# A change to a kernel

A Trainium2 kernel in raw Bass. Each change is traced through the code before it is run; then its result is given, and at the end why.

## The inputs

From the reference program:

~~~python
kernel_name = 'mk_xattn_ffn_d2_seqx_r4_c04e23'
~~~

The reference program's inputs, by name, type and shape:

~~~text
x: float32 [1, 2048, 256]
ctx_512: float32 [1, 1601, 128]
L0_xattn_Wq: float32 [256, 256]
L0_xattn_bq: float32 [256]
L0_xattn_Wk: float32 [128, 256]
L0_xattn_bk: float32 [256]
L0_xattn_Wv: float32 [128, 256]
L0_xattn_bv: float32 [256]
L0_xattn_Wo: float32 [256, 256]
L0_xattn_bo: float32 [256]
L0_ffn_r1_w: float32 [128, 262]
L0_ffn_r1_b: float32 [128]
L0_ffn_r2_w: float32 [32, 128]
L0_ffn_w_up: float32 [32, 1024, 256]
L0_ffn_w_down: float32 [32, 256, 512]
L0_ffn_a_up: float32 [16, 256, 256]
L0_ffn_a_down: float32 [16, 256, 128]
L1_xattn_ln1_g: float32 [256]
L1_xattn_ln1_b: float32 [256]
L1_xattn_ln2_g: float32 [256]
L1_xattn_ln2_b: float32 [256]
L1_xattn_a1_wq: float32 [16, 256, 32]
L1_xattn_a1_wk: float32 [16, 256, 32]
L1_xattn_a1_wv: float32 [16, 256, 32]
L1_xattn_a1_li1_w: float32 [512, 256]
L1_xattn_a1_li1_b: float32 [256]
L1_xattn_a1_lnx_g: float32 [256]
L1_xattn_a1_lnx_b: float32 [256]
L1_xattn_a1_lny_g: float32 [256]
L1_xattn_a1_lny_b: float32 [256]
L1_xattn_a1_ln3_g: float32 [256]
L1_xattn_a1_ln3_b: float32 [256]
L1_xattn_a1_li2_w: float32 [256, 1024]
L1_xattn_a1_li2_b: float32 [1024]
L1_xattn_a1_li3_w: float32 [1024, 256]
L1_xattn_a1_li3_b: float32 [256]
L1_xattn_a2_wq: float32 [16, 256, 32]
L1_xattn_a2_wk: float32 [16, 128, 32]
L1_xattn_a2_wv: float32 [16, 128, 32]
L1_xattn_a2_li1_w: float32 [512, 256]
L1_xattn_a2_li1_b: float32 [256]
L1_xattn_a2_lnx_g: float32 [256]
L1_xattn_a2_lnx_b: float32 [256]
L1_xattn_a2_lny_g: float32 [128]
L1_xattn_a2_lny_b: float32 [128]
L1_xattn_a2_ln3_g: float32 [256]
L1_xattn_a2_ln3_b: float32 [256]
L1_xattn_a2_li2_w: float32 [256, 1024]
L1_xattn_a2_li2_b: float32 [1024]
L1_xattn_a2_li3_w: float32 [1024, 256]
L1_xattn_a2_li3_b: float32 [256]
L1_ffn_gate_w: float32 [16, 256]
L1_ffn_gate_bias: float32 [16]
L1_ffn_gate_proj: float32 [16, 352, 256]
L1_ffn_up_proj: float32 [16, 352, 256]
L1_ffn_down_proj: float32 [16, 256, 352]
L1_ffn_shared_gate_w: float32 [704, 256]
L1_ffn_shared_up_w: float32 [704, 256]
L1_ffn_shared_down_w: float32 [256, 704]
~~~

## The kernel

This version passes the check below. Parts that the changes do not touch are left out, as marked.

~~~python
from collections import deque
from contextlib import ExitStack
import numpy as np
import concourse.bass as bass
from concourse import mybir
F32 = mybir.dt.float32
F16 = mybir.dt.float16
U32 = mybir.dt.uint32
ALU = mybir.AluOpType
ACT = mybir.ActivationFunctionType
AX = mybir.AxisListType
P = 128
T = 2048
D = 256
S = 1601
C = 128
NT = T // P
KC = D // P
CH = 512
NCH = T // CH
TPC = CH // P
HEADS = 16
HG = 4
NG = HEADS // HG
SLOT = 32
STACK = 3 * SLOT
# ... lines 27 to 52 left out
FREE_SEMS = deque()
def phase(nc, name):
# ... lines 55 to 60 left out
    def sb(n, shape, dt=F32):
        return ctx.enter_context(nc.sbuf_tensor(f"{name}_{n}", shape, dt))
    def ps(n, shape, dt=F32):
        return ctx.enter_context(nc.psum_tensor(f"{name}_{n}", shape, dt))
    def sem(n):
        sems.append(nc.alloc_semaphore(f"{name}_{n}", FREE_SEMS.popleft()))
        return sems[-1]
    return ctx, sb, ps, sem
def load_constants(nc, a, cols, rows, ident, ones, x_sb):
    ctx, sb, ps, sem = phase(nc, "init")
    with ctx:
# ... lines 72 to 80 left out
        def _(pool):
            pool.memset(ident[:, :], 0.0).then_inc(zeroed, 1)
            pool.memset(ones[:, :], 1.0)
            pool.wait_ge(zeroed, 1)
            pool.affine_select(out=ident[:, :], in_=ident[:, :], compare_op=ALU.not_equal, fill=1.0, base=0,
                               pattern=[[-1, P]], channel_multiplier=1).then_inc(made, 1)
            pool.wait_ge(made, 1)
def layernorm(nc, name, src, dst, rows, width, affine=None, outs=(), ident=None):
    ctx, sb, ps, sem = phase(nc, name)
    n = len(rows)
    nk = width // P
    with ctx:
# ... lines 93 to 97 left out
        tp = ps("tp", [P, 4, CH]) if outs else None
# ... lines 99 to 103 left out
        spans = [(0, len(full), P)] + [(t, t + 1, rows[t]) for t in range(n) if rows[t] < P]
        groups = [(k, t0, min(t0 + TPC, n)) for t0 in range(0, n, TPC) for k in range(nk)]
        @block.vector
        def _(dve):
            dve.memset(eps[:, :], EPS).then_inc(eps_set, 1)
            for t in range(n):
                r = rows[t]
                dve.bn_stats(stats[:r, t, :], src[:r, t, :]).then_inc(stats_done, 1)
# ... lines 112 to 115 left out
            for i, (t0, t1, r) in enumerate(spans):
                dve.wait_ge(std_ready, i + 1)
                dve.reciprocal(rstd[:r, t0:t1], std[:r, t0:t1]).then_inc(rstd_ready, 1)
            dve.wait_ge(rstd_ready, len(spans))
            for t in range(n):
                r = rows[t]
                i = dve.tensor_scalar(dst[:r, t, :], src[:r, t, :], mv[:r, t, 0:1], rstd[:r, t:t + 1],
                                      ALU.subtract, ALU.mult)
                if affine is None:
# ... lines 125 to 127 left out
            if affine is not None:
                for t in range(n):
                    dve.wait_ge(normed, t + 1)
                    dve.tensor_tensor(dst[:, t, :], dst[:, t, :], affine[0], ALU.mult).then_inc(scaled, 1)
                for t in range(n):
                    dve.wait_ge(scaled, t + 1)
                    dve.tensor_tensor(dst[:, t, :], dst[:, t, :], affine[1], ALU.add).then_inc(ready, 1)
        @block.scalar
        def _(act):
            act.wait_ge(eps_set, 1)
            act.wait_ge(var_ready, n)
            for t0, t1, r in spans:
                act.activation(std[:r, t0:t1], mv[:r, t0:t1, 1], ACT.Sqrt, bias=eps[:r, 0:1]).then_inc(std_ready, 1)
            for i, (k, t0, t1) in enumerate(groups if outs else ()):
                w = sum(rows[t0:t1])
                act.wait_ge(turned, i + 1)
                for target, g, b in outs:
                    o = target[:, k, P * t0:P * t0 + w]
                    if g is None:
                        last = act.activation(o, tp[:, i % 4, :w], ACT.Copy)
                    else:
                        last = act.activation(o, tp[:, i % 4, :w], ACT.Identity, bias=b[:, k:k + 1], scale=g[:, k:k + 1])
                last.then_inc(taken, 1)
        if outs:
            @block.tensor
            def _(pe):
                for i, (k, t0, t1) in enumerate(groups):
                    pe.wait_ge(ready, t1)
                    if i >= 4:
                        pe.wait_ge(taken, i - 3)
                    for t in range(t0, t1):
                        r = rows[t]
# ... lines 160 to 166 stand in the diff
    kch = chunks_of(nkeys)
    nmx = 4
    mxw = (nkeys + nmx - 1) // nmx
    mxs = [min(mxw * i, nkeys - mxw) for i in range(nmx)]
# ... lines 171 to 185 stand in the diff
        work = [("q", n + 2)] if n + 2 < NC else []
# ... lines 187 to 194 stand in the diff
        wqs = sb("wqs", [P, NG, nkq, P])
# ... lines 196 to 223 stand in the diff
            eng.wait_ge(stacked[i % NST], MOVES * (i // NST + 1))
        @block.sync
        def _(sp):
            sp.dma_start(wks[:, :, :, :], wk.rearrange("g p k n -> p g k n")).then_inc(w_loaded, 16)
            sp.dma_start(wqs[:, :, :, :], wq.rearrange("g p k n -> p g k n")).then_inc(w_loaded, 16)
            sp.dma_start(wvs[:, :, :, :], wv.rearrange("g p k n -> p g k n")).then_inc(w_loaded, 16)
            for u in order:
                if u[0] in "kq":
                    i = staged[u]
                    sp.wait_ge(split_ready, i + 1)
                    if u[0] == "k":
                        g, (o, w) = u[1], kch[u[2]]
                        if g >= 2:
                            sp.wait_ge(pv_done, nkt * NCH * (g - 1))
                        dst = [ks[SLOT * s:SLOT * s + SLOT, g % 2, j, o:o + w] for s in range(3) for j in range(HG)]
# ... lines 239 to 247 stand in the diff
                        sp.dma_start(d, stage[h:h + SLOT, i % NST, parts[m // HG], :w]).then_inc(stacked[i % NST], 16)
                if u[0] == "turn":
# ... lines 250 to 266 stand in the diff
                pool.wait_ge(part_cleared, n + 1)
                for kt in range(nkt):
                    i = diagonal_of(n, kt)
                    if i is not None:
                        pool.wait_ge(exp_done, 2 * (nkt * n + kt + 1))
                        if TPC * n + i >= 2:
                            before_n, before_kt = (n, kt - 2) if i >= 2 else (n - 1, TPC * ((n - 1) % NCH) + i + 2)
                            pool.wait_ge(pv_done, nkt * before_n + before_kt + 1)
                        pool.tensor_tensor(em[:, kt % 2, :, :], e[:, (nkt * n + kt) % ering, :, P * i:P * i + P],
                                           later[:, :].unsqueeze(1).to_broadcast([P, HG, P]), ALU.mult).then_inc(masked, 1)
                    if kt in shared[n]:
                        m = nshared[n] + shared[n].index(kt)
                        pool.wait_ge(exp_done, 2 * (nkt * n + kt + 1))
                        if m:
                            pool.wait_ge(part_added, m)
                        pool.tensor_tensor(part_sum[:, :, :], part_sum[:, :, :], e[:, (nkt * n + kt) % ering, :, :],
# ... lines 283 to 288 stand in the diff
                    act.wait_ge(sc_ready, 2 * m + half + 1)
                    if m >= ering:
                        act.wait_ge(pv_done, m - ering + 1)
                        n, kt = (m - ering) // nkt, (m - ering) % nkt
                        if kt in shared[n]:
# ... lines 294 to 305 stand in the diff
                    w = kch[u[2]][1] if u[0] == "k" else CH
                    bias = bk if u[0] == "k" else bq
                    bias = bias[:, g:g + 1] if bias is not None else 0.0
                    high, low = (stage[:, m % NST, k, :w] for k in range(2))
                    dve.wait_ge(unit_ready, i + 1)
                    if m >= NST:
                        dve.wait_ge(stacked[m % NST], MOVES * (m // NST))
                    dve.tensor_scalar(high, src[:, :w], bias, None, ALU.add).then_inc(high_ready, 1)
                    dve.wait_ge(high_ready, m + 1)
                    last = dve.scalar_tensor_tensor(out=low, in0=src[:, :w], scalar=bias, in1=high, op0=ALU.add, op1=ALU.subtract)
                    last.then_inc(split_ready, 1)
                    dve.wait_ge(split_ready, m + 1)
                    dve.sem_inc(unit_taken, 1)
                elif u[0] == "v":
                    g, b = u[1:]
                    dve.wait_ge(unit_ready, i + 1)
                    if g >= 2:
                        dve.wait_ge(pv_done, nkt * NCH * (g - 1))
                    ts = range(4 * b, min(4 * b + 4, nkt))
                    whole = [t for t in ts if kt_rows[t] == P]
                    src = src[:, :].rearrange("p (t n) -> p t n", n=P)
                    if whole:
                        last = dve.tensor_copy(v[:, g % 2, whole[0]:whole[-1] + 1, :], src[:, :len(whole), :])
                    for t in ts:
                        r = kt_rows[t]
                        if r < P:
                            last = dve.tensor_copy(v[:r, g % 2, t, :], src[:r, t - 4 * b, :])
                    last.then_inc(unit_taken, 1)
                elif u[0] == "max":
# ... lines 335 to 340 stand in the diff
                    dve.tensor_reduce(row_max[:, :, :], part_max[:, :, :, :], AX.X, ALU.max).then_inc(rowmax_ready, 1)
                    dve.wait_ge(unit_ready, i + 1)
                    if n:
                        dve.wait_ge(negmax_loaded, 16 * HG * n)
# ... lines 345 to 367 stand in the diff
                        last = pe.matmul(dst[:, :w], wks[:, g, k, :], xk[:, k, o:o + w], start=(k == 0), stop=(k == nkk - 1))
                elif u[0] == "q":
                    g, o = u[1] // NCH, CH * (u[1] % NCH)
                    for k in range(nkq):
                        last = pe.matmul(dst[:, :], wqs[:, g, k, :], xq[:, k, o:o + CH], start=(k == 0), stop=(k == nkq - 1))
                elif u[0] == "v":
                    g, b = u[1:]
                    for t in range(4 * b, min(4 * b + 4, nkt)):
                        r = kt_rows[t]
                        o = dst[:r, P * (t - 4 * b):P * (t - 4 * b) + P]
                        for k in range(nkk):
                            last = pe.matmul(o, xk[:, k, P * t:P * t + r], wvs[:, g, k, :], start=(k == 0),
                                             stop=(k == nkk - 1 and bv is None))
                        if bv is not None:
                            last = pe.matmul(o, ones[0:1, :r], bv[0:1, g, :], start=False, stop=True)
# ... lines 383 to 395 stand in the diff
                last.then_inc(unit_ready, 1)
            def score(n, kt, half):
                m = nkt * n + kt
                r = kt_rows[kt]
                if m >= 1:
                    pe.wait_ge(exp_done, 2 * (m - 1) + half + 1)
# ... lines 402 to 408 stand in the diff
                r = kt_rows[kt]
# ... lines 410 to 416 stand in the diff
                diagonal = causal and i < TPC
                if diagonal:
                    pe.wait_ge(masked, TPC * n + i + 1)
                for j in range(HG):
                    h = SLOT * j
                    w = v[:r, n // NCH % 2, kt, h:h + SLOT]
                    stop = kt == nkt - 1
                    if not diagonal:
                        last = pe.matmul(po[h:h + SLOT, :], w, e[:r, m % ering, j, :], start=(kt == first), stop=stop)
                        continue
# ... lines 427 to 438 stand in the diff
                    for j in range(HG):
                        h = SLOT * j
                        pe.matmul(pd[h:h + SLOT, :], ones[:, :SLOT], part_sum[:, j, :], start=False, stop=False)
                for j in range(HG):
                    h = SLOT * j
# ... lines 444 to 479 stand in the diff
        wo = sb("wo", [P, NG, D])
        y = [ps(f"y{i}", [P, D]) for i in range(4)]
        w_loaded, y_ready, summed, biased = sem("w_loaded"), sem("y_ready"), sem("summed"), sem("biased")
        block = ctx.enter_context(nc.Block())
        @block.sync
        def _(sp):
            sp.dma_start(wo[:, :, :], wo_dram).then_inc(w_loaded, 16)
        @block.tensor
        def _(pe):
            pe.wait_ge(w_loaded, 16)
            for t in range(NT):
                if t >= 4:
                    pe.wait_ge(summed, t - 3)
                for g in range(NG):
                    last = pe.matmul(y[t % 4][:, :], ot[:, g, P * t:P * t + P], wo[:, g, :], start=(g == 0), stop=(g == NG - 1))
                last.then_inc(y_ready, 1)
        @block.vector
        def _(dve):
            for t in range(NT):
                dve.wait_ge(y_ready, t + 1)
                dve.tensor_tensor(dst[:, t, :], y[t % 4][:, :], res[:, t, :], ALU.add).then_inc(summed, 1)
        @block.gpsimd
        def _(pool):
            for t in range(NT):
                pool.wait_ge(summed, t + 1)
                pool.tensor_tensor(dst[:, t, :], dst[:, t, :], bias, ALU.add).then_inc(biased, 1)
def gelu_ffn(nc, name, xt, w2_dram, w3_dram, b2, b3, xo, adds, dst):
    ctx, sb, ps, sem = phase(nc, name)
    nj = FF // P
    with ctx:
        w2 = sb("w2", [P, KC, FF])
        w3 = sb("w3", [P, nj, D])
        h = sb("h", [P, 2, nj, CH])
        hp = [ps(f"hp{i}", [P, CH]) for i in range(4)]
        y = [ps(f"y{i}", [P, D]) for i in range(4)]
# ... lines 515 to 522 left out
        def _(pool):
            for i, add in enumerate(adds):
# ... lines 525 to 531 left out
        def _(pe):
            pe.wait_ge(w_loaded, 32)
            def hidden(c, j):
# ... lines 535 to 537 left out
                for k in range(KC):
                    last = pe.matmul(hp[n % 4][:, :], w2[:, k, P * j:P * j + P], xt[:, k, CH * c:CH * c + CH],
                                     start=(k == 0), stop=(k == KC - 1))
                last.then_inc(h_ready, 1)
            def out(t):
                pe.wait_ge(h_done, nj * (t // TPC + 1))
                if t >= 4:
                    pe.wait_ge(summed, t - 3)
                q = P * (t % TPC)
                for j in range(nj):
                    last = pe.matmul(y[t % 4][:, :], h[:, t // TPC % 2, j, q:q + P], w3[:, j, :], start=(j == 0), stop=(j == nj - 1))
                last.then_inc(y_ready, 1)
            for c in range(NCH + 1):
                for i in range(nj):
                    if c < NCH:
                        hidden(c, i)
                    if c >= 1 and i % 2 == 1:
                        out(TPC * (c - 1) + i // 2)
        @block.scalar
        def _(act):
            for n in range(nj * NCH):
                c, j = n // nj, n % nj
                act.wait_ge(h_ready, n + 1)
                if c >= 2 and j == 0:
                    act.wait_ge(y_ready, TPC * (c - 1))
                act.activation(h[:, c % 2, j, :], hp[n % 4][:, :], ACT.Gelu, bias=b2[:, j:j + 1]).then_inc(h_done, 1)
        @block.vector
        def _(dve):
            for t in range(NT):
                dve.wait_ge(y_ready, t + 1)
                dve.wait_ge(based, len(adds) + t + 1)
                dve.tensor_tensor(dst[:, t, :], y[t % 4][:, :], xo[:, t, :], ALU.add).then_inc(summed, 1)
class Chain:
    def __init__(self, engine, sem):
        self.engine, self.sem, self.n = engine, sem, 0
# ... lines 573 to 576 left out
def over(ap, n):
    return ap.unsqueeze(2).to_broadcast([ap.shape[0], ap.shape[1], n])
def router_stats(nc, z, zst, ident):
    ctx, sb, ps, sem = phase(nc, "stats")
    with ctx:
# ... lines 582 to 590 left out
        def _(dve):
# ... lines 592 to 608 left out
            for c in range(NCH):
                dve.wait_ge(turned, c + 1)
                dve.tensor_copy(zst[:NSTAT, CH * c:CH * c + CH], tp[c][:, :]).then_inc(taken, 1)
        @block.scalar
        def _(act):
            act.wait_ge(sums_ready, 1)
            act.activation(f[:, :, 4], sq[:, :], ACT.Sqrt, scale=float(D)).then_inc(roots_ready, 1)
            act.activation(f[:, :, 1], mv[:, :, 1], ACT.Sqrt, scale=D / (D - 1.0)).then_inc(roots_ready, 1)
# ... lines 617 to 624 left out
def router(nc, a, zt, zst, r1b, wc, picks, ident):
    ctx, sb, ps, sem = phase(nc, "router")
    with ctx:
# ... lines 628 to 636 left out
        at = sb("at", [P, NT, 8], U32)
# ... lines 638 to 640 left out
        one = sb("one", [P, NT, E0])
# ... lines 642 to 656 left out
        def _(pe):
# ... lines 658 to 666 left out
            for t in range(NT):
                pe.wait_ge(h_done, t // TPC + 1)
# ... lines 669 to 676 left out
        def _(act):
            for c in range(NCH):
                act.wait_ge(h_ready, c + 1)
                act.activation(h[:, CH * c:CH * c + CH], hp[c % 2][:, :], ACT.Gelu, bias=r1b).then_inc(h_done, 1)
# ... lines 681 to 683 left out
        def _(dve):
# ... lines 685 to 709 left out
            for c in range(NCH):
                dve.wait_ge(turned, c + 1)
                dve.tensor_copy(picks[:, CH * c:CH * c + CH], tp[c][:, :]).then_inc(taken, 1)
def choose(nc, a, picks, z, wc, x_sb, slots, ident):
    ctx, sb, ps, sem = phase(nc, "choose")
    with ctx:
        other = sb("other", [E0, T])
        val = sb("val", [E0, CAP])
        at = sb("at", [E0, CAP], U32)
# ... lines 719 to 730 left out
        def _(dve):
            link = Chain(dve, chain)
            buf = [picks, other]
            for r in range(CAP // 8):
                src, dst = buf[r % 2], buf[(r + 1) % 2]
# ... lines 736 to 744 left out
        def _(pe):
            pe.wait_ge(at_ready, 1)
            pe.transpose(tp[:, :], atf[:, :], ident[:E0, :E0]).then_inc(turned, 1)
def experts(nc, a, slots, x_sb, ident):
    ctx, sb, ps, sem = phase(nc, "experts")
# ... lines 750 to 752 left out
    with ctx:
# ... lines 754 to 840 left out
        def _(dve):
            with dve.Fori(0, NP) as i:
# ... lines 843 to 847 left out
                for s in range(2):
# ... lines 849 to 851 left out
                    dve.scalar_tensor_tensor(out=h[s][:, NJ, :], in0=sg[s][:, NJ, :], scalar=0.05, in1=up[s][:, NJ, :],
                                             op0=ALU.mult, op1=ALU.mult).then_inc(h_done, 1)
                for s in range(2):
                    dve.wait_ge(y_ready, 2 * i + s + 1)
                    dve.wait_ge(added, 32 * i)
                    dve.tensor_scalar(ye[s][:, :], y[s][:, :], we[:, s:s + 1], None, ALU.mult).then_inc(ye_ready, 1)
def gate1(nc, a, xt, gate_bias, cw):
    ctx, sb, ps, sem = phase(nc, "gate1")
    with ctx:
# ... lines 861 to 864 left out
        hi = sb("hi", [P, NT * G1, 2])
        lo = sb("lo", [P, NT * G1, 2])
# ... lines 867 to 870 left out
        at = sb("at", [P, NT, 8], U32)
# ... lines 872 to 898 left out
        def _(dve):
# ... lines 900 to 907 left out
            link(dve.tensor_tensor(lo[:, :, :], four[:, :, 0:2], four[:, :, 2:4], ALU.min))
            dve.tensor_tensor(t1[:, :], hi[:, :, 0], hi[:, :, 1], ALU.min)
            link(dve.tensor_tensor(t2[:, :], lo[:, :, 0], lo[:, :, 1], ALU.max))
            link(dve.tensor_tensor(t1[:, :], t1[:, :], t2[:, :], ALU.max))
            link(dve.tensor_tensor(t2[:, :], hi[:, :, 0], hi[:, :, 1], ALU.max))
# ... lines 913 to 924 left out
            link(dve.tensor_tensor(four, four, over(m4[:, :, :].rearrange("p t g -> p (t g)"), E1 // G1), ALU.mult))
# ... lines 926 to 939 left out
            link(dve.tensor_tensor(sco[:, :, :], sco[:, :, :], m16[0][:, :, :], ALU.mult))
            link(dve.tensor_reduce(tot[:, :], sco[:, :, :], AX.X, ALU.add))
            link(dve.tensor_scalar(tot[:, :], tot[:, :], 1e-20, None, ALU.add))
            link(dve.reciprocal(tot[:, :], tot[:, :]))
            link(dve.tensor_tensor(cw[:, :, :E1], sco[:, :, :], over(tot[:, :], E1), ALU.mult))
def moe(nc, a, xt, cw, x_sb, out):
    ctx, sb, ps, sem = phase(nc, "moe")
    it_rows = tiles_of(EI)
    NI = len(it_rows)
    UP, DN = KC * EI, 2 * KC * EI
    WN = DN + NI * D
    NE = E1 + SH
    NPAIR = NE // 2
    NU = 2 * NCH * NI
    NY = 2 * NT
    PRODUCTS = ((0, 0), (0, 1), (1, 0))
    with ctx:
        w = [sb(f"w{i}", [P, WN]) for i in range(2)]
        wp = [sb(f"wp{i}", [P, 2, WN], F16) for i in range(2)]
        xp = sb("xp", [P, 2, KC, T], F16)
        sg = sb("sg", [P, 2, CH])
        hf = sb("hf", [P, 2, CH])
        h = sb("h", [P, 2, 2, NI, CH], F16)
        gp = [ps(f"gp{i}", [P, CH]) for i in range(2)]
        up = [ps(f"up{i}", [P, CH]) for i in range(2)]
        y = [ps(f"y{i}", [P, D]) for i in range(4)]
# ... lines 966 to 982 left out
        def _(pe):
            def hidden(i, s, c, it):
                n = NI * (NCH * s + c) + it
                r = it_rows[it]
                pe.wait_ge(hf_ready, NU * i + max(n - 1, 0))
                for dst, off in ((gp[n % 2], 0), (up[n % 2], UP)):
                    for k in range(KC):
                        o = off + EI * k + P * it
                        for m, (pw, px) in enumerate(PRODUCTS):
                            last = pe.matmul(dst[:r, :], wp[s][:, pw, o:o + r], xp[:, px, k, CH * c:CH * c + CH],
                                             start=(k == 0 and m == 0), stop=(k == KC - 1 and m == 2))
                last.then_inc(gu_ready, 1)
            def out_tile(i, s, t):
                n = NT * s + t
                c = NCH * s + t // TPC
                pe.wait_ge(h_done, NU * i + NI * (c + 1))
                pe.wait_ge(summed, NY * i + max(n - 3, 0))
                q = P * (t % TPC)
                for it in range(NI):
                    r = it_rows[it]
                    o = DN + D * it
                    for m, (ph, pw) in enumerate(PRODUCTS):
                        last = pe.matmul(y[n % 4][:, :], h[:r, c % 2, ph, it, q:q + P], wp[s][:r, pw, o:o + D],
                                         start=(it == 0 and m == 0), stop=(it == NI - 1 and m == 2))
                last.then_inc(y_ready, 1)
            def pair(i):
                for c in range(2 * NCH + 1):
                    if c % NCH == 0 and c < 2 * NCH:
                        pe.wait_ge(w_split, 2 * i + c // NCH + 1)
                    for it in range(NI):
# ... lines 1013 to 1019 stand in the diff
                pair(i)
        @block.scalar
        def _(act):
            def silu(i, n):
                r = it_rows[n % NI]
                act.wait_ge(gu_ready, NU * i + n + 1)
                act.wait_ge(hf_ready, NU * i + max(n - 1, 0))
                act.activation(sg[:r, n % 2, :], gp[n % 2][:r, :], ACT.Silu).then_inc(silu_done, 1)
            def high(i, n):
                it, c = n % NI, n // NI
                r = it_rows[it]
                act.wait_ge(hf_ready, NU * i + n + 1)
                if it == 0:
                    act.wait_ge(y_ready, NY * i + TPC * max(c - 1, 0))
                act.activation(h[:r, c % 2, 0, it, :], hf[:r, n % 2, :], ACT.Copy).then_inc(h_high, 1)
# ... lines 1035 to 1041 left out
        def _(dve):
            def product(i, n):
                r = it_rows[n % NI]
                dve.wait_ge(silu_done, NU * i + n + 1)
                dve.wait_ge(h_done, NU * i + max(n - 1, 0))
                dve.tensor_tensor(hf[:r, n % 2, :], sg[:r, n % 2, :], up[n % 2][:r, :], ALU.mult).then_inc(hf_ready, 1)
            def low(i, n):
                it, c = n % NI, n // NI
                r = it_rows[it]
                dve.wait_ge(h_high, NU * i + n + 1)
                dve.tensor_tensor(h[:r, c % 2, 1, it, :], hf[:r, n % 2, :], h[:r, c % 2, 0, it, :], ALU.subtract).then_inc(h_done, 1)
            def add(i, n):
# ... lines 1054 to 1057 left out
                dve.scalar_tensor_tensor(out=x_sb[:, t, :], in0=y[n % 4][:, :], scalar=cw[:, t, bass.ds(2 * i + s, 1)],
                                         in1=x_sb[:, t, :], op0=ALU.mult, op1=ALU.add).then_inc(summed, 1)
# ... lines 1060 to 1065 left out
            def pair(i, last):
                for c in range(2 * NCH + 1):
                    for it in range(NI):
                        if c < 2 * NCH:
                            n = NI * c + it
                            product(i, n)
                            if n:
                                low(i, n - 1)
# ... lines 1074 to 1080 stand in the diff
                    if c == NCH + 1 and not last:
                        split(i + 1, 0)
            dve.tensor_copy(xp[:, 0, :, :], xt[:, :, :]).then_inc(x_high, 1)
            dve.wait_ge(x_high, 1)
            dve.tensor_tensor(xp[:, 1, :, :], xt[:, :, :], xp[:, 0, :, :], ALU.subtract).then_inc(x_split, 1)
            dve.wait_ge(w_loaded[0], 16)
            dve.tensor_copy(wp[0][:, 0, :], w[0][:, :]).then_inc(w_high, 1)
# ... lines 1088 to 1092 left out
def program(nc, a, out, stop=99, dump=None):
# ... lines 1094 to 1101 left out
    with top:
        def sb(n, shape, dt=F32):
            return top.enter_context(nc.sbuf_tensor(n, shape, dt))
# ... lines 1105 to 1114 left out
        ident, ones = sb("ident", [P, P]), sb("ones", [P, P])
        x = sb("x", [P, NT, D])
        a["ident"] = ident
        load_constants(nc, a, cols, rows, ident, ones, x)
        def col(n):
            o, k = COLS[n]
            return cols[:, o:o + k]
        def row(n):
            o, k = ROWS[n]
            return rows[:, o:o + k]
        def scope():
            c = ExitStack()
            return c, lambda n, shape, dt=F32: c.enter_context(nc.sbuf_tensor(n, shape, dt))
        c, sb1 = scope()
        with c:
            ot = sb1("ot_0", [P, NG, T])
            c2, sb2 = scope()
            with c2:
                ct, xt = sb2("ct_0", [P, 1, S]), sb2("xt_0", [P, KC, T])
                c3, sb3 = scope()
                with c3:
                    ctx_block(nc, a, "ctx_t", ct)
# ... lines 1137 to 1143 stand in the diff
        c, sb1 = scope()
        with c:
            slots = sb1("slots", [P, E0], U32)
            c2, sb2 = scope()
            with c2:
                z, wc, picks = sb2("z", [P, NT, D]), sb2("wc", [P, NT, E0]), sb2("picks", [E0, T])
                zt, zst = sb2("zt", [P, KC, T]), sb2("zst", [NSTAT, T])
                layernorm(nc, "ln_z", x, z, rows_t, D, outs=[(zt, None, None)], ident=ident)
                router_stats(nc, z, zst, ident)
                router(nc, a, zt, zst, col("r1b"), wc, picks, ident)
                choose(nc, a, picks, z, wc, x, slots, ident)
            experts(nc, a, slots, x, ident)
# ... lines 1156 to 1158 left out
        with c:
            r = x
            layernorm(nc, "ln_xx", x, r, rows_t, D)
            layernorm(nc, "ln1", r, r, rows_t, D, affine=(row("ln1_g"), row("ln1_b")))
            for n, p in enumerate(("a1", "a2")):
                if n == 1:
                    layernorm(nc, "ln2", r, r, rows_t, D, affine=(row("ln2_g"), row("ln2_b")))
                c2, sb2 = scope()
                with c2:
                    ot = sb2(f"{p}_ot", [P, NG, T])
                    c3, sb3 = scope()
                    with c3:
                        xq = sb3(f"{p}_xq", [P, KC, T])
                        if n == 0:
                            xk, nkk, nkeys = sb3(f"{p}_xk", [P, KC, T]), KC, T
                        else:
                            xk, nkk, nkeys = sb3(f"{p}_xk", [P, 1, S]), 1, S
                        c4, sb4 = scope()
                        with c4:
                            xn = sb4(f"{p}_xn", [P, NT, D])
                            outs = [(xq, col(p + "_lnx_g"), col(p + "_lnx_b"))]
                            if n == 0:
                                outs.append((xk, col(p + "_lny_g"), col(p + "_lny_b")))
                            layernorm(nc, p + "_lnx", r, xn, rows_t, D, outs=outs, ident=ident)
                        if n == 1:
                            c4, sb4 = scope()
                            with c4:
                                cr = sb4("ctx_rows", [P, len(rows_s), C])
                                load_ctx_rows(nc, a, cr)
                                layernorm(nc, p + "_lny", cr, cr, rows_s, C,
                                          outs=[(xk, col(p + "_lny_g"), col(p + "_lny_b"))], ident=ident)
                        attention(nc, a, p, a[p + "_wq"], a[p + "_wk"], a[p + "_wv"], xq, KC, xk, nkk, nkeys, SLOT ** -0.5, n == 0,
                                  ot, ones, ering=2 if n == 0 else 4)
                    xo = sb2(f"{p}_xo", [P, NT, D])
                    project_out(nc, p + "_out", ot, a[p + "_wo"], row(p + "_li1_b"), r, xo)
                    xt = sb2(f"{p}_xt", [P, KC, T])
                    c3, sb3 = scope()
                    with c3:
                        xn = sb3(f"{p}_xn3", [P, NT, D])
                        layernorm(nc, p + "_ln3", xo, xn, rows_t, D, outs=[(xt, col(p + "_ln3_g"), col(p + "_ln3_b"))], ident=ident)
                    adds = [r]
                    if n == 1:
                        adds.append(sb2("x2", [P, NT, D]))
                        load_tokens(nc, a["acc"], adds[1])
                    gelu_ffn(nc, p + "_ffn", xt, a[p + "_li2"], a[p + "_li3"], col(p + "_li2_b"), row(p + "_li3_b"), xo, adds, r)
# ... lines 1204 to 1207 left out
        with c:
            xn = sb1("m_xn", [P, NT, D])
            layernorm(nc, "m_ln", x, xn, rows_t, D, outs=[(xt, None, None)], ident=ident)
        gate1(nc, a, xt, row("gate_bias"), cw)
        moe(nc, a, xt, cw, x, out)
def ctx_block(nc, a, name, ct):
    ctx, sb, ps, sem = phase(nc, name)
# ... lines 1215 to 1221 left out
def load_tokens(nc, source, target):
    ctx, sb, ps, sem = phase(nc, "tokens_in")
# ... lines 1224 to 1230 left out
def load_ctx_rows(nc, a, cr):
    ctx, sb, ps, sem = phase(nc, "ctx_rows_in")
# ... lines 1233 to 1241 left out
def laid_out(i):
# ... lines 1243 to 1246 left out
    def slots(w, heads_width):
        k = w.shape[0]
        o = np.zeros((k, HEADS, SLOT), np.float32)
        o[:, :, :heads_width] = w.reshape(k, HEADS, heads_width)
        return o.reshape(k, HEADS * SLOT)
# ... lines 1252 to 1254 left out
    dk = D // HEADS
    o = {"x": i["x"], "ctx": i["ctx_512"][0], "ctx_t": i["ctx_512"][0].T}
    o["wq0"] = grouped(slots(i["L0_xattn_Wq"], dk))
    o["wk0"] = grouped(slots(i["L0_xattn_Wk"], dk))
    o["wv0"] = grouped(slots(i["L0_xattn_Wv"], dk))
    o["wo0"] = blocks(slots(i["L0_xattn_Wo"].T, dk).T)
# ... lines 1261 to 1268 left out
    for p in ("a1", "a2"):
        for n in "qkv":
            w = i[f"L1_xattn_{p}_w{n}"]
            o[f"{p}_w{n}"] = grouped(w.transpose(1, 0, 2).reshape(w.shape[1], HEADS * SLOT))
# ... lines 1273 to 1278 left out
    down = np.concatenate([i["L1_ffn_down_proj"], i["L1_ffn_shared_down_w"].reshape(D, SH, EI).transpose(1, 0, 2)])
    n = E1 + SH
    gu = [w.transpose(0, 2, 1).reshape(n, KC, P, EI).transpose(0, 2, 1, 3).reshape(n, P, -1) for w in (gate, upw)]
    ni = (EI + P - 1) // P
    dn = np.zeros((n, ni * P, D), np.float32)
    dn[:, :EI] = down.transpose(0, 2, 1)
# ... lines 1285 to 1290 stand in the diff
        if n not in vec:
            vec[n] = i["L1_xattn_" + n]
    o["cols"] = np.concatenate([vec[n].reshape(-1, P).T for n in COLS], 1)
    o["rows"] = np.concatenate([vec[n] for n in ROWS])[None]
    return {k: np.ascontiguousarray(v) for k, v in o.items()}
def kernel(**inputs):
# ... lines 1297 to 1305 left out
~~~

## The check

Each version is built for the chip and then run in the instruction-level simulator with its race detector on. The run must end, and the outputs must be finite and agree with the reference within bounds. A version can fail by a data race, a semaphore race, a deadlock, NaN or inf, wrong values, a read of memory that it has not written, or a refusal by the build. The simulator fills memory that was never written with NaN and refuses most reads of bytes that still belong to an earlier tile. The race detector takes semaphore waits and drains, with what follows from them, as order. Queue order serves between TensorE's matmuls and transposes, except in the row-tile case below; on another engine it does not order a compute instruction's write after an earlier compute instruction's read, whatever the distance. It also counts as data races, when nothing orders them, two engines on one PSUM bank and 32-partition quadrant, reads included; two matmuls from different row tiles of one tiling mode into one bank and quadrant; and two Pool instructions in which different Q7 cores both read or both write the same 16 partitions, the cores being counted from each operand's start partition. A wait on an engine's compute instruction covers its earlier compute instructions. Most reads of SBUF or PSUM bytes last written under another tensor's name are refused, padding included.

## Change 1, to the kernel above

~~~diff
--- before.py
+++ after.py
@@ -160,7 +160,7 @@
                         o = P * (t - t0)
                         last = pe.transpose(tp[:, i % 4, o:o + r], dst[:r, t, P * k:P * k + P], ident[:r, :r])
                     last.then_inc(turned, 1)
-def attention(nc, a, name, wq, wk, wv, xq, nkq, xk, nkk, nkeys, scale, causal, ot, ones, bq=None, bk=None, bv=None, ering=4):
+def attention(nc, a, name, wq, wk, wv, xq, nkq, xk, nkk, nkeys, scale, causal, ot, ones, bq=None, bk=None, bv=None, ering=4, ones_at=None):
     ctx, sb, ps, sem = phase(nc, name)
     kt_rows = tiles_of(nkeys)
     nkt = len(kt_rows)
@@ -171,15 +171,26 @@
     nvb = (nkt + 3) // 4
     NC = NG * NCH
     NST = 3
+    NQ = 3
+    NWB = 2 if ones_at is None else 3
+    own_sum = ones_at is None
+    NCOPY = 2 if own_sum else 1
+    den_at = 0 if own_sum else ones_at
     MOVES = 16 * 3 * HG
-    def maxima(n):
-        return [("max", n, t, j, i) for t in range(TPC) for j in range(HG) for i in range(nmx)] + [("turn", n)]
+    def maxima(n, spans=range(nmx)):
+        return [("max", n, t, j, i) for i in spans for t in range(TPC) for j in range(HG)]
     def diagonal_of(n, kt):
         i = kt - TPC * (n % NCH)
         return i if causal and 0 <= i < TPC else None
-    shared = [[kt for kt in range(1, nkt - 2, 3) if not causal or kt >= TPC * (n % NCH + 1)] for n in range(NC)]
+    shared = [[kt for kt in range(1, nkt - 2, 3 if causal else 2) if own_sum and (not causal or kt >= TPC * (n % NCH + 1))]
+              for n in range(NC)]
     nshared = [sum(len(x) for x in shared[:n]) for n in range(NC + 1)]
-    before = [("k", 0, c) for c in range(len(kch))] + [("q", 0), ("q", 1)] + [("v", 0, b) for b in range(nvb)] + maxima(0)
+    before = [("k", 0, 0), ("q", 0), ("k", 0, 1)]
+    for i in range(nmx):
+        before += maxima(0, [i]) + ([("k", 0, i + 2)] if i + 2 < len(kch) else [])
+        if i == 1:
+            before += [("v", 0, b) for b in range(nvb)] + [("q", 1)]
+    before.append(("turn", 0))
     during = []
     for n in range(NC):
         g, qc = n // NCH, n % NCH
@@ -187,8 +198,13 @@
         if g + 1 < NG:
             work += {0: [("k", g + 1, c) for c in range(2)], 1: [("k", g + 1, c) for c in range(2, len(kch))],
                      2: [("v", g + 1, b) for b in range(nvb)]}.get(qc, [])
-        during.append(work + (maxima(n + 1) if n + 1 < NC else []))
-    order = before + [u for work in during for u in work]
+        if n + 1 < NC:
+            work += maxima(n + 1) + [("turn", n + 1)]
+        if 0 < n < NC - 1:
+            work[10:10], work[16:16] = [("divisors", n - 1)], [("divide", n - 1)]
+        during.append(work)
+    after = [(u, n) for n in (NC - 2, NC - 1) for u in ("divisors", "divide")]
+    order = before + [u for work in during for u in work] + after
     number = {u: i for i, u in enumerate(order)}
     staged = {u: i for i, u in enumerate(u for u in order if u[0] in "kq")}
     with ctx:
@@ -196,28 +212,31 @@
         wks = sb("wks", [P, NG, nkk, P])
         wvs = sb("wvs", [P, NG, nkk, P])
         stage = sb("stage", [P, NST, 2, CH], F16)
-        qs = sb("qs", [P, HG, NCH, CH], F16)
+        qs = sb("qs", [P, HG, NQ, CH], F16)
         ks = sb("ks", [P, 2, HG, nkeys + nkeys % 2], F16)
         v = sb("v", [P, 2, nkt, P])
         e = sb("e", [P, ering, HG, CH])
         em = sb("em", [P, 2, HG, P]) if causal else None
         later = sb("later", [P, P]) if causal else None
-        part_sum = sb("part_sum", [P, HG, CH])
+        part_sum = sb("part_sum", [P, HG, CH]) if own_sum else None
         part_max = sb("part_max", [P, HG, TPC, nmx])
         row_max = sb("row_max", [P, HG, TPC])
         neg_max = sb("neg_max", [HG * TPC, P], F16)
-        rden = sb("rden", [P, CH])
-        wb = [ps(f"wb{i}", [P, CH]) for i in range(2)]
+        inverse = sb("inverse", [P, TPC, HG])
+        spread = sb("spread", [P, TPC, HG, SLOT])
+        oc = sb("oc", [P, CH])
+        dc = sb("dc", [P, CH]) if own_sum else oc
+        wb = [ps(f"wb{i}", [P, CH]) for i in range(NWB)]
         sc = [ps(f"sc{i}", [P, 2, CH]) for i in range(2)]
         po = ps("po", [P, CH])
-        pd = ps("pd", [P, CH])
+        pd = ps("pd", [P, CH]) if own_sum else None
         w_loaded, ones_set, mask_filled = sem("w_loaded"), sem("ones_set"), sem("mask_filled")
         unit_ready, unit_taken, high_ready = sem("unit_ready"), sem("unit_taken"), sem("high_ready")
         split_ready = sem("split_ready")
         stacked = [sem(f"stacked{i}") for i in range(NST)]
         rowmax_ready, negmax_ready, negmax_loaded = sem("rowmax_ready"), sem("negmax_ready"), sem("negmax_loaded")
         sc_ready, exp_done, masked, pv_done = sem("sc_ready"), sem("exp_done"), sem("masked"), sem("pv_done")
-        rden_ready, o_taken, part_added, part_cleared = sem("rden_ready"), sem("o_taken"), sem("part_added"), sem("part_cleared")
+        o_taken, inverse_spread, part_added, part_cleared = sem("o_taken"), sem("inverse_spread"), sem("part_added"), sem("part_cleared")
         block = ctx.enter_context(nc.Block())
         def wait_stacked(eng, unit):
             i = staged[unit]
@@ -239,9 +258,9 @@
                         parts = (0, 1, 0)
                     else:
                         n, w = u[1], CH
-                        if n >= NCH:
-                            sp.wait_ge(pv_done, nkt * (n - NCH + 1))
-                        dst = [qs[SLOT * s:SLOT * s + SLOT, j, n % NCH, :] for s in range(3) for j in range(HG)]
+                        if n >= NQ:
+                            sp.wait_ge(pv_done, nkt * (n - NQ + 1))
+                        dst = [qs[SLOT * s:SLOT * s + SLOT, j, n % NQ, :] for s in range(3) for j in range(HG)]
                         parts = (0, 0, 1)
                     for m, d in enumerate(dst):
                         h = SLOT * (m % HG)
@@ -250,17 +269,18 @@
                     n = u[1]
                     sp.wait_ge(negmax_ready, n + 1)
                     for j in range(HG):
-                        sp.dma_start(qs[STACK:STACK + 1, j, n % NCH, :].rearrange("o (t q) -> o t q", t=TPC),
+                        sp.dma_start(qs[STACK:STACK + 1, j, n % NQ, :].rearrange("o (t q) -> o t q", t=TPC),
                                      neg_max[TPC * j:TPC * j + TPC, :]).then_inc(negmax_loaded, 16)
         @block.gpsimd
         def _(pool):
+            pool.memset(ks[STACK:STACK + 1, :, :, :], 1.0).then_inc(ones_set, 1)
             if causal:
                 pool.memset(later[:, :], 1.0).then_inc(mask_filled, 1)
                 pool.wait_ge(mask_filled, 1)
                 pool.affine_select(out=later[:, :], in_=later[:, :], compare_op=ALU.is_gt, fill=0.0, base=0,
                                    pattern=[[-1, P]], channel_multiplier=1).then_inc(mask_filled, 1)
                 pool.wait_ge(mask_filled, 2)
-            for n in range(NC):
+            for n in range(NC if own_sum else 0):
                 if n:
                     pool.wait_ge(pv_done, nkt * n)
                 pool.memset(part_sum[:, :, :], 0.0).then_inc(part_cleared, 1)
@@ -283,6 +303,13 @@
                                            ALU.add).then_inc(part_added, 1)
         @block.scalar
         def _(act):
+            def copy_sums(n):
+                act.wait_ge(pv_done, nkt * (n + 1))
+                if n:
+                    act.wait_ge(unit_taken, number[("divide", n - 1)] + 1)
+                act.activation(oc[:, :], po[:, :], ACT.Copy).then_inc(o_taken, 1)
+                if own_sum:
+                    act.activation(dc[:, :], pd[:, :], ACT.Copy).then_inc(o_taken, 1)
             for m in range(nkt * NC):
                 r = kt_rows[m % nkt]
                 for half in range(2):
@@ -294,12 +321,14 @@
                             act.wait_ge(part_added, nshared[n] + shared[n].index(kt) + 1)
                     act.activation(e[:r, m % ering, 2 * half:2 * half + 2, :], sc[half][:r, :, :], ACT.Exp,
                                    scale=scale).then_inc(exp_done, 1)
+                if m and m % nkt == 0:
+                    copy_sums(m // nkt - 1)
+            copy_sums(NC - 1)
         @block.vector
         def _(dve):
-            dve.memset(ks[STACK:STACK + 1, :, :, :], 1.0).then_inc(ones_set, 1)
             def take(u):
                 i = number[u]
-                src = wb[i % 2]
+                src = wb[i % NWB]
                 if u[0] in "kq":
                     m = staged[u]
                     g = u[1] if u[0] == "k" else u[1] // NCH
@@ -335,6 +364,16 @@
                     n, t, j, k = u[1:]
                     dve.wait_ge(unit_ready, i + 1)
                     dve.tensor_reduce(part_max[:, j, t, k:k + 1], src[:, :mxw], AX.X, ALU.max).then_inc(unit_taken, 1)
+                elif u[0] == "divisors":
+                    dve.wait_ge(unit_ready, i + 1)
+                    dve.reciprocal(inverse[:, :, :], src[:, :TPC * HG].rearrange("p (t j) -> p t j", j=HG)).then_inc(unit_taken, 1)
+                    dve.wait_ge(unit_taken, i + 1)
+                    dve.tensor_copy(spread[:, :, :, :], inverse[:, :, :].unsqueeze(3).to_broadcast([P, TPC, HG, SLOT])).then_inc(
+                        inverse_spread, 1)
+                elif u[0] == "divide":
+                    g, o = u[1] // NCH, CH * (u[1] % NCH)
+                    dve.wait_ge(unit_ready, i + 1)
+                    dve.tensor_tensor(ot[:, g, o:o + CH], oc[:, :], src[:, :], ALU.mult).then_inc(unit_taken, 1)
                 else:
                     n = u[1]
                     dve.wait_ge(unit_taken, i)
@@ -345,23 +384,15 @@
                     dve.tensor_scalar(neg_max[:, :], src[:HG * TPC, :P], -1.0, None, ALU.mult).then_inc(negmax_ready, 1)
                     dve.wait_ge(negmax_ready, n + 1)
                     dve.sem_inc(unit_taken, 1)
-            for u in before:
+            for u in order:
                 take(u)
-            for n in range(NC):
-                g, qc = n // NCH, n % NCH
-                for u in during[n]:
-                    take(u)
-                dve.wait_ge(pv_done, nkt * (n + 1))
-                dve.reciprocal(rden[:, :], pd[:, :]).then_inc(rden_ready, 1)
-                dve.wait_ge(rden_ready, n + 1)
-                dve.tensor_tensor(ot[:, g, CH * qc:CH * qc + CH], po[:, :], rden[:, :], ALU.mult).then_inc(o_taken, 1)
         @block.tensor
         def _(pe):
             def unit(u):
                 i = number[u]
-                dst = wb[i % 2]
-                if i >= 2:
-                    pe.wait_ge(unit_taken, i - 1)
+                dst = wb[i % NWB]
+                if i >= NWB:
+                    pe.wait_ge(unit_taken, i - NWB + 1)
                 if u[0] == "k":
                     g, (o, w) = u[1], kch[u[2]]
                     for k in range(nkk):
@@ -383,13 +414,24 @@
                 elif u[0] == "max":
                     n, t, j, k = u[1:]
                     g = n // NCH
-                    if (t, j, k) == (0, 0, 0):
+                    if (t, j) == (0, 0):
                         wait_stacked(pe, ("q", n))
                         if n % NCH == 0:
-                            for c in range(len(kch)):
-                                wait_stacked(pe, ("k", g, c))
-                    last = pe.matmul(dst[:, :mxw], qs[:STACK, j, n % NCH, P * t:P * t + P],
+                            for c, (o, w) in enumerate(kch):
+                                if o < mxs[k] + mxw:
+                                    wait_stacked(pe, ("k", g, c))
+                    last = pe.matmul(dst[:, :mxw], qs[:STACK, j, n % NQ, P * t:P * t + P],
                                      ks[:STACK, g % 2, j, mxs[k]:mxs[k] + mxw], start=True, stop=True)
+                elif u[0] == "divisors":
+                    pe.wait_ge(o_taken, NCOPY * (u[1] + 1))
+                    pick = a["ident"][:, :].rearrange("p (j d) -> p j d", d=SLOT)[:, :, den_at]
+                    for t in range(TPC):
+                        last = pe.matmul(dst[:, HG * t:HG * t + HG], dc[:, P * t:P * t + P], pick, start=True, stop=True)
+                elif u[0] == "divide":
+                    pe.wait_ge(inverse_spread, u[1] + 1)
+                    for t in range(TPC):
+                        last = pe.matmul(dst[:, P * t:P * t + P], spread[:, t, :, :].rearrange("p j d -> p (j d)"),
+                                         a["ident"][:, :], start=True, stop=True)
                 else:
                     pe.wait_ge(rowmax_ready, u[1] + 1)
                     last = pe.transpose(dst[:HG * TPC, :P], row_max[:, :, :].rearrange("p j t -> p (j t)"), a["ident"][:, :])
@@ -402,7 +444,7 @@
                 for i in range(2):
                     j = 2 * half + i
                     last = pe.matmul(sc[half][:r, i, :], ks[:STACK + 1, n // NCH % 2, j, P * kt:P * kt + r],
-                                     qs[:STACK + 1, j, n % NCH, :], start=True, stop=True)
+                                     qs[:STACK + 1, j, n % NQ, :], start=True, stop=True)
                 last.then_inc(sc_ready, 1)
             def sum_values(n, kt):
                 m = nkt * n + kt
@@ -410,7 +452,7 @@
                 first = TPC * (n % NCH) if causal else 0
                 pe.wait_ge(exp_done, 2 * m + 2)
                 if kt == 0 and n:
-                    pe.wait_ge(o_taken, n)
+                    pe.wait_ge(o_taken, NCOPY * n)
                 if kt < first:
                     return
                 i = kt - first
@@ -427,12 +469,12 @@
                     if i:
                         pe.matmul(po[h:h + SLOT, :P * i], w, e[:r, m % ering, j, :P * i], start=False, stop=False)
                     pe.matmul(po[h:h + SLOT, P * i:P * i + P], w, em[:r, kt % 2, j, :], start=(i == 0), stop=stop)
-                if kt in shared[n]:
+                if not own_sum or kt in shared[n]:
                     last.then_inc(pv_done, 1)
             def sum_weights(n, kt):
                 m = nkt * n + kt
                 r = kt_rows[kt]
-                if kt in shared[n]:
+                if not own_sum or kt in shared[n]:
                     return
                 if kt == nkt - 1:
                     pe.wait_ge(part_added, nshared[n + 1])
@@ -444,36 +486,34 @@
                     last = pe.matmul(pd[h:h + SLOT, :], ones[:r, :SLOT], e[:r, m % ering, j, :],
                                      start=(kt == 0), stop=(kt == nkt - 1))
                 last.then_inc(pv_done, 1)
-            pe.wait_ge(ones_set, 1)
             pe.wait_ge(w_loaded, 48)
             for u in before:
                 unit(u)
-            for n in range(NC):
-                work = iter(during[n])
-                steps = 4 * (nkt - 1)
-                sent, step = 0, 0
-                def some_work():
-                    nonlocal sent, step
-                    step += 1
-                    while sent < min(len(during[n]), -(-len(during[n]) * step // steps)):
-                        unit(next(work))
-                        sent += 1
-                pe.wait_ge(negmax_loaded, 16 * HG * (n + 1))
-                for kt in range(nkt + 1):
-                    if kt < nkt:
-                        score(n, kt, 0)
-                        some_work()
-                    if kt >= 1:
-                        sum_values(n, kt - 1)
-                        some_work()
-                    if kt < nkt:
-                        score(n, kt, 1)
-                        some_work()
-                    if kt >= 1:
-                        sum_weights(n, kt - 1)
-                        some_work()
-                for u in work:
-                    unit(u)
+            pe.wait_ge(ones_set, 1)
+            steps = 4 * (nkt - 2)
+            for m in range(nkt * NC + 1):
+                n, kt = m // nkt, m % nkt
+                work = during[n] if n < NC else []
+                def some_work(step):
+                    lo, hi = (-(-len(work) * min(i, steps) // steps) for i in (step, step + 1))
+                    for u in work[lo:hi]:
+                        unit(u)
+                if kt == 0 and n < NC:
+                    pe.wait_ge(negmax_loaded, 16 * HG * (n + 1))
+                if n < NC:
+                    score(n, kt, 0)
+                some_work(4 * kt)
+                if m:
+                    sum_values((m - 1) // nkt, (m - 1) % nkt)
+                some_work(4 * kt + 1)
+                if n < NC:
+                    score(n, kt, 1)
+                some_work(4 * kt + 2)
+                if m:
+                    sum_weights((m - 1) // nkt, (m - 1) % nkt)
+                some_work(4 * kt + 3)
+            for u in after:
+                unit(u)
 def project_out(nc, name, ot, wo_dram, bias, res, dst):
     ctx, sb, ps, sem = phase(nc, name)
     with ctx:
@@ -1013,7 +1053,7 @@
                         if c < 2 * NCH:
                             hidden(i, c // NCH, c % NCH, it)
                         if c >= 1:
-                            for q in range(TPC * it // NI, TPC * (it + 1) // NI):
+                            for q in range(TPC * max(it - 1, 0) // (NI - 1), TPC * it // (NI - 1)):
                                 out_tile(i, (c - 1) // NCH, TPC * ((c - 1) % NCH) + q)
             pe.wait_ge(x_split, 1)
             with pe.Fori(0, NPAIR) as i:
@@ -1074,7 +1114,7 @@
                         elif it == 0:
                             low(i, NU - 1)
                         if c >= 1:
-                            for q in range(TPC * it // NI, TPC * (it + 1) // NI):
+                            for q in range(TPC * max(it - 1, 0) // (NI - 1), TPC * it // (NI - 1)):
                                 add(i, TPC * (c - 1) + q)
                     if c == 1:
                         split(i, 1)
@@ -1137,7 +1177,7 @@
                     xn = sb3("xn_0", [P, NT, D])
                     layernorm(nc, "ln_0", x, xn, rows_t, D, outs=[(xt, None, None)], ident=ident)
                 attention(nc, a, "xa0", a["wq0"], a["wk0"], a["wv0"], xt, KC, ct, 1, S, (D // HEADS) ** -0.5, False, ot, ones,
-                          bq=col("bq0"), bk=col("bk0"), bv=row("bv0").rearrange("p (g n) -> p g n", n=P))
+                          bq=col("bq0"), bk=col("bk0"), bv=row("bv0").rearrange("p (g n) -> p g n", n=P), ones_at=D // HEADS)
             project_out(nc, "out0", ot, a["wo0"], row("bo0"), x, x)
         if stop == 0:
             return finish(x)
@@ -1285,6 +1325,7 @@
     o["wm"] = np.concatenate([*gu, dn.reshape(n, ni, P, D).transpose(0, 2, 1, 3).reshape(n, P, -1)], 2)
     vec = {"bq0": slots(i["L0_xattn_bq"][None], dk)[0], "bk0": slots(i["L0_xattn_bk"][None], dk)[0], "r1b": i["L0_ffn_r1_b"],
            "bo0": i["L0_xattn_bo"], "bv0": slots(i["L0_xattn_bv"][None], dk)[0], "gate_bias": i["L1_ffn_gate_bias"]}
+    vec["bv0"][dk::SLOT] = 1.0
     for n in ("ln1_g", "ln1_b", "ln2_g", "ln2_b"):
         vec[n] = i["L1_xattn_" + n]
     for n in list(COLS) + list(ROWS):
~~~

### Trace

1. Hunks in order.
- Signature: `ones_at`, set to 16 for `xa0` only.
- Set-up: `NQ`, `NWB`, `NCOPY`, `den_at`; `maxima` with the span outermost; `shared` stride; new `before`.
- `during` and `after` gain "divisors" and "divide".
- Buffers: `qs` with 3 slots; `inverse`, `spread`, `oc`, `dc`; PSUM `wb`, `pd`; semaphore `inverse_spread`.
- SP: `qs` slot `n % NQ`, with the `pv_done` wait.
- Pool: the memset of `ks[STACK:STACK + 1]` moves here from VectorE; the loop is skipped without `own_sum`.
- ScalarE: `copy_sums` reads `po` and `pd`, increments `o_taken`.
- VectorE: two new units; the reciprocal tail and `rden_ready` are removed.
- TensorE: per-span `wait_stacked`, two new units, `o_taken` count, `pv_done` source, flattened loop, `ones_set` wait moved.
- `moe`: `q` ranges on TensorE and VectorE.
- Host: `vec["bv0"][dk::SLOT] = 1.0`.

2. Space. PSUM in `xa0` is 3 + 4 + 1 = 8 banks; with `own_sum` it is 2 + 4 + 1 + 1 = 8. In SBUF, `qs` loses 4096 bytes and `rden` 2048; `spread`, `oc` and `dc` add 6144 and `inverse` 64. Growth is 64 bytes.

3. `before`. `chunks_of` is left out; the loop places k0 to k3, matching chunks of `CH`. For 1601 keys `mxw` = 401 and `mxs` = 0, 401, 802, 1200. The staged order is k0, q0, k1, k2, k3, q1, in slots 0, 1, 2, 0, 1, 2. Span 0 ends at 401 and waits for k0 and q0. Span 1 ends at 802 and adds k1 (`stacked[2]` ≥ 192). Span 2 ends at 1203 and adds k2 (`stacked[0]` ≥ 384). Span 3 adds k3. Can a later DMA meet one of these waits? A slot is refilled only after `dve.wait_ge(stacked[m % NST], MOVES * (m // NST))`, which closes it. The max units read `ks[:STACK]` only, so `ones_set` is first needed at `score`, and the wait stands before the loop.

4. `qs` ring. q3 writes slot 0 after `pv_done` ≥ `nkt`, when chunk 0 is finished. q15 waits for 13·`nkt`, chunk 12, also slot 0. The "turn" DMA for chunk n follows that wait on SP. Can it deadlock? q(n+2) opens `during[n]` and SP needs `pv_done` ≥ `nkt`·n, which TensorE gives by step 3 of `kt` = 0. With 70 units over 44 steps, ceil(210/44) = 5 units come first: q, k, k, max, max. They need only stage slots and q(n+1) from earlier chunks, whose DMAs SP has already issued. `negmax_loaded` ≥ 64(n+1) depends on turn n, issued inside chunk n−1. No cycle forms.

5. `copy_sums`. After both exps of m = `nkt`·n, ScalarE waits for `pv_done` ≥ `nkt`·n. TensorE issues `score` 0, `sum_values(m-1)`, `score` 1 and `sum_weights(m-1)` in the same trip, so the count arrives. `po` and `pd` are rewritten only after `pe.wait_ge(o_taken, NCOPY * n)` at (n, 0). One `pv_done` comes per m: from `sum_values` in `xa0`, otherwise from exactly one of the two functions, since a shared `kt` exceeds `first`. "divisors" at index 10 is issued no earlier than step 6, after the copy can run. At the tail, `copy_sums(15)` waits for divide 14, which `after` places before divisors 15. The counts agree.

6. New tiles. `oc` and `dc` are rewritten after `unit_taken` ≥ number(divide n−1) + 1, which follows TensorE's read of `dc` through `unit_ready`. VectorE reads `oc` behind the chain `o_taken`, TensorE, `unit_ready`. The `inverse` read is guarded by `dve.wait_ge(unit_taken, i + 1)`. The next reciprocal follows the earlier copy through `inverse_spread`, the divide matmul and `unit_ready`. `spread` is ordered by the same chain. Each VectorE instruction has at most one PSUM input. The four `start=True` matmuls write disjoint columns and accumulate nothing, so clearing the bank's bits is harmless.

7. Values. `pick` holds identity columns 32j + `den_at`, so `dc.T @ pick` gives [token, head] denominators. `spread.T @ ident` returns [(head, d), token]. In `xa0`, slot column 16 has zero weight and bias 1, so `po` row 32j + 16 is the sum of `e`. The matching `ot` row becomes 1 and meets a zero row of `wo0`, built by `slots`. For `a2`, `shared` = 1, 3, 5, 7, 9, all full tiles, still guarded by `part_added`. The arithmetic holds.

8. The moved memset and its Pool neighbours. `pool.memset(ks[STACK:STACK + 1, :, :, :], 1.0).then_inc(ones_set, 1)` starts at partition 96. Counted from the operand's start, core 0 writes into partitions 96 to 111. In `xa0` the Pool block holds nothing else. In `a1` the next line is `pool.memset(later[:, :], 1.0)`, which starts at partition 0, so core 6 writes partitions 96 to 111. Is anything between them? Pool never waits on `ones_set`; the only wait on it is TensorE's, and `pool.wait_ge(mask_filled, 1)` comes after the second memset. The Trainium skill, in "GPSIMD Engine Reference", warns that consecutive Pool instructions are no barrier between Q7 cores, because each core starts the next instruction when its own share ends. The check counts two Pool instructions whose different cores write the same 16 partitions as a data race when nothing orders them. This pair meets that rule on every schedule. `a2` repeats it: at n = 0, `pool.memset(part_sum[:, :, :], 0.0)` follows with `if n:` skipping the wait.

9. `moe`. `EI` is left out; the ranges need `NI` ≥ 2. For `NI` = 3 they give nothing, 0..1, 2..3; for `NI` = 2, nothing, then 0..3. Each c still covers all four tiles on both engines. `out_tile` needs `h_done` from the `low` issued at `it` = 0, which now precedes every `add`. `high` waits on tiles of chunk c−2, issued one c earlier. The printed waits stay satisfiable.

10. Weighing. Space, counts, tile ordering and values close in steps 2 to 7 and 9, and `xa0` should run clean. The first open fault is the unordered pair of Pool memsets at the start of the `a1` attention, partition 96 against partition 0; `a2` repeats it. It does not depend on timing. The remaining doubt is whether the detector applies the rule to writes in different tensors; its wording goes by partitions, not bytes. The forecast is a data race reported in `a1`.

Verdict before the run: it fails with a data race (chance of passing: 17 in 100).

### Result

The version failed with a data race.

~~~text
RaceCondition: Serialization hazard (Pool instruction with Q7 core 0 writing SBUF partitions 96-111 then Pool instruction with Q7 core 6 writing SBUF partitions 96-111): the earlier instruction is Pool instruction #92 and engine Pool is only synchronized with Pool instructions through #91 when the current instruction issues; two Q7 cores both reading, or both writing, the same 16 SBUF partitions at the same time can corrupt data and hang the Pool engine (seen on trn2 hardware). Make the Pool engine wait for the earlier instruction's completion before it issues the current one.
Earlier instruction:
I-11637 :  PL Memset out=[dt.float16@a1_ks_set+1572864:[[16384, 1], [1, 16384]]] mode=Const constant=15360  update:S[a1_ones_set]++1
Current instruction:
I-11638 :  PL Memset out=[dt.float32@a1_later_set:[[128, 128], [1, 128]]] mode=Const constant=1065353216  update:S[a1_mask_filled]++1
~~~

## Trying a fix

Step 8 of the trace found this fault: I-11637 is the `a1` memset of `ks`, I-11638 that of `later`, and cores 0 and 6 share partitions 96-111. A Pool wait on `ones_set` orders that pair and, in `a2`, the `part_sum` memset too, keeping the memset on Pool.

~~~diff
--- before.py
+++ after.py
@@ -275,4 +275,5 @@
         def _(pool):
             pool.memset(ks[STACK:STACK + 1, :, :, :], 1.0).then_inc(ones_set, 1)
+            pool.wait_ge(ones_set, 1)
             if causal:
                 pool.memset(later[:, :], 1.0).then_inc(mask_filled, 1)
~~~

Pool now issues nothing in an attention block until its `ks` memset has completed, so both `later` in `a1` and `part_sum` in `a2` are ordered behind it. `ones_set` reaches 1 from that memset, which Pool issues first in the block and behind no wait, so Pool and TensorE can both wait on it without a cycle. No tile or semaphore is added. The remaining risk is a fault that the first one hid in the later attention blocks or in `moe`. Chance of passing: 86 in 100.

The patched version passed the check.

The run confirms that the added Pool wait on `ones_set` removes the reported race, and no further fault shows in `a1`, `a2` or `moe`; the patched version was not run on a chip. The patch cures the fault and keeps the memset on Pool. It gives up the overlap of that memset with the next Pool instruction. In `xa0` nothing follows the memset on Pool, so the wait orders no pair there.

## Why change 1 failed

The deciding rule comes from the check and its message: two Q7 cores must not both write the same 16 partitions unsynchronized, even in different tensors. Before the change the `ks` memset ran on VectorE, so no such Pool write preceded the memset of `later` or of `part_sum`.

The message says that the hazard can corrupt data and hang the Pool engine, as seen on trn2 hardware. This kernel was not run on a chip.

The trace in hindsight. The forecast was right, and step 8 decided it. The SBUF count of step 2 holds only with `own_sum`: in `xa0`, `dc` is `oc` and `part_sum` is not allocated, so the space shrinks there. The message settles the doubt of step 10: the rule holds across tensors. The second fault that step 8 named, `part_sum` after the `ks` memset in `a2`, was not reported, since `a1` comes first; in the patched version the added wait precedes that memset too. The pass supports steps 3 to 7 and 9 in the simulator only. Step 3 rested on the left-out `chunks_of`, step 9 on the left-out `EI`.

To carry over. When a compute instruction is moved onto Pool, compare its operands' start partitions with those of the other Pool instructions that nothing orders against it. If different Q7 cores, counted from each operand's start, both write or both read the same 16 partitions, look for a Pool wait or drain between them that covers the earlier instruction, even across different tensors.
